# A change to a kernel

A Trainium2 kernel in raw Bass. Each change is traced through the code before it is run; then its result is given, and at the end why.

## The inputs

From the reference program:

~~~python
kernel_name = 'mk_macaron_d2_jaxref_r8_185e1e'
~~~

The reference program's inputs, by name, type and shape:

~~~text
L0_attn_x: float32 [16, 256, 128]
L0_attn_qkv_w: float32 [384, 128]
L0_attn_qkv_b: float32 [384]
L0_attn_out_w: float32 [128, 128]
L0_attn_out_b: float32 [128]
L0_attn_decay_alpha: float32 [16]
L0_ffn_router_w: float32 [160, 128]
L0_ffn_expert_bias: float32 [160]
L0_ffn_w_gate: float32 [160, 64, 128]
L0_ffn_w_down: float32 [160, 128, 64]
L0_ffn_w_gate_shared: float32 [64, 128]
L0_ffn_w_down_shared: float32 [128, 64]
L1_attn_Wq: float32 [128, 128]
L1_attn_bq: float32 [128]
L1_attn_Wk: float32 [128, 16]
L1_attn_bk: float32 [16]
L1_attn_Wv: float32 [128, 16]
L1_attn_bv: float32 [16]
L1_attn_Wo: float32 [128, 128]
L1_attn_bo: float32 [128]
L1_ffn_W1: float32 [512, 128]
L1_ffn_b1: float32 [512]
L1_ffn_W2: float32 [128, 512]
L1_ffn_b2: float32 [128]
L1_ffn_scale: float32 []
~~~

## The kernel

This version passes the check below. Parts that the changes do not touch are left out, as marked.

~~~python
from contextlib import ExitStack
import numpy as np
import concourse.bass as bass
from concourse import mybir
F32 = mybir.dt.float32
F16 = mybir.dt.float16
ALU = mybir.AluOpType
ACT = mybir.ActivationFunctionType
AX = mybir.AxisListType
P = 128
BATCHES, SEQ, D = 16, 256, 128
TILES = 4
BLK = TILES * P
BLOCKS = BATCHES * SEQ // BLK
NB = BLK // SEQ
QT = SEQ // P
HEADS, HD = 16, 8
HG = HEADS // 4
EXPERTS, INTER, TOPK = 160, 64, 8
# ... lines 20 to 22 left out
EG = SLOTS // GROUPS
PAIRS = EG // 2
CHUNKS = PAIRS * GROUPS
PAD = 16
W1KEYS = P + 2 * PAD
HF, HJ = 512, 4
EPS = 1e-5
NEG = -1e30
STAGES = 6
# ... lines 32 to 47 stand in the diff
        table[entry] = (at_col, width)
        at_col += width
    table["_all"] = (0, at_col)
def build(nc, x, params, consts, sel16, wmoe, out):
    x_v = x.rearrange("b s d -> (b s) d").rearrange("(i t p) d -> i p t d", p=P, t=TILES)
    out_v = out.rearrange("b s d -> (b s) d").rearrange("(i t p) d -> i p t d", p=P, t=TILES)
    with ExitStack() as ctx:
        def sb(name, shape, dt=F32):
            return ctx.enter_context(nc.sbuf_tensor(name, shape, dt))
        def sem(name):
            return ctx.enter_context(nc.semaphore(name))
        par = sb("par", [P, PARAMS["_all"][1]])
# ... lines 60 to 71 stand in the diff
        xs = sb("xs", [P, TILES, P])
        xout = sb("xout", [P, TILES, P])
        xn = sb("xn", [P, TILES, P])
        xT = sb("xT", [P, NB, SEQ + 2 * PAD])
        stats = sb("stats", [P, TILES, 6])
        mv = sb("mv", [P, TILES, 2])
        vare = sb("vare", [P, TILES])
# ... lines 79 to 86 stand in the diff
        comb16 = sb("comb16", [P, TILES * GROUPS, 2 * EG], F16)
        combT = sb("combT", [2 * EG, GROUPS, BLK], F16)
        shared = sb("shared", [P, 4, BLK])
# ... lines 90 to 108 stand in the diff
        hid = work[:, 0:4, :].rearrange("p (b r) (c q) -> p b (r c) q", b=NB, c=2)
        bank = [ctx.enter_context(nc.psum_tensor(f"bank{n}", [P, 512], F32)) for n in range(8)]
        b_xT = bank[0]
        def pc(name):
            a, w = PARAMS[name]
            return par[:, a:a + w]
        def cc(name, rows=P):
            a, w = CONSTS[name]
            return con[0:rows, a:a + w]
        ident = cc("ident")
# ... lines 119 to 121 left out
        params_in, consts_in, w_in = sem("params_in"), sem("consts_in"), [sem(f"w_in{r}") for r in range(3)]
        w_hi, w_lo = sem("w_hi"), sem("w_lo")
        setup_pool, setup_dve, setup_act, decay_ready = sem("setup_pool"), sem("setup_dve"), sem("setup_act"), sem("decay_ready")
        x_in, x_taken, out_ready, stored = sem("x_in"), sem("x_taken"), sem("out_ready"), sem("stored")
        dve_step, carried = sem("dve_step"), sem("carried")
        var_ready, rstd_ready = sem("var_ready"), sem("rstd_ready")
        xn_ready, xT_raw, xT_ready = sem("xn_ready"), sem("xT_raw"), sem("xT_ready")
        router_raw, logits_ready, probs_ready = sem("router_raw"), sem("logits_ready"), sem("probs_ready")
        x_split, comb_ready = sem("x_split"), sem("comb_ready")
        combT_raw, combT_ready = sem("combT_raw"), sem("combT_ready")
        gate_raw, spread_raw = sem("gate_raw"), sem("spread_raw")
        silu_done, weighted = sem("silu_done"), sem("weighted")
        h_hi, h_lo, h_used = sem("h_hi"), sem("h_lo"), sem("h_used")
# ... lines 135 to 143 stand in the diff
            return work[:].rearrange("p a b -> p (a b)")[:, r * 1024:r * 1024 + 2 * GROUPS * P]
        def piece(m, r, lo):
            return wm[:, m * 3 + r, lo:4 * GROUPS:2, :]
# ... lines 147 to 152 left out
        def _(sp):
            sp.dma_start(par[:], params).then_inc(params_in, 16)
            sp.dma_start(con[:], consts).then_inc(consts_in, 16)
            sp.dma_start(xin[:], x_v[0]).then_inc(x_in, 16)
# ... lines 157 to 163 stand in the diff
                    sp.wait_ge(w_hi, m * 3 + (r - 2))
                    sp.wait_ge(w_lo, m * 3 + (r - 2))
                    sp.dma_start(stage(r), wmoe[m * 3 + r]).then_inc(w_in[r], 16)
            with sp.Fori(0, BLOCKS - 1) as i:
                sp.wait_ge(x_taken, i + 1)
                sp.dma_start(xin[:], x_v[i + 1]).then_inc(x_in, 16)
                sp.wait_ge(out_ready, i + 1)
                sp.dma_start(out_v[i], xout[:]).then_inc(stored, 16)
            sp.wait_ge(out_ready, BLOCKS)
            sp.dma_start(out_v[BLOCKS - 1], xout[:]).then_inc(stored, 16)
            sp.wait_ge(stored, 16 * (BLOCKS + 1))
        @block.gpsimd
# ... lines 176 to 184 stand in the diff
            pool.wait_ge(setup_dve, 5)
            for h in range(HEADS):
                nc.gpsimd.tensor_scalar(decay_tab[:, h, :], cc("negdist"), alpha[:, 3, h:h + 1], None,
                                        ALU.mult).then_inc(decay_ready, 1)
            with pool.Fori(0, BLOCKS) as i:
                for s in range(STAGES):
                    pool.wait_ge(var_ready, i * STAGES + (s + 1))
                    nc.gpsimd.tensor_tensor(rstd[:], vare[:], cc("pow"), ALU.pow).then_inc(rstd_ready, 1)
        @block.tensor
# ... lines 194 to 200 stand in the diff
                def transposes(s):
                    pe.wait_ge(xn_ready, i * STAGES + (s + 1))
                    for t in range(TILES):
                        mm = nc.tensor.transpose(b_xT[:, t * P:(t + 1) * P], xn[:, t, :], ident)
                    mm.then_inc(xT_raw, 1)
                    pe.wait_ge(xT_ready, i * STAGES + (s + 1))
                def moe(s, u):
                    transposes(s)
                    for t in range(TILES):
                        mm = nc.tensor.matmul(bank[1 + t // 2][:, (t % 2) * 256:(t % 2) * 256 + EXPERTS],
                                              xT_tile(t), pc("router"), start=True, stop=True)
                    mm.then_inc(router_raw, 1)
                    pe.wait_ge(comb_ready, i * 2 + (u + 1))
                    for g in range(GROUPS):
                        dst = bank[4 + g // 2][:, (g % 2) * 256:(g % 2 + 1) * 256].bitcast(F16)
# ... lines 216 to 218 left out
                    mm.then_inc(combT_raw, 1)
# ... lines 220 to 256 left out
                    for t in range(TILES):
                        mm = nc.tensor.transpose(b_xT[:, t * P:(t + 1) * P], yT[:, t * P:(t + 1) * P], ident)
                    mm.then_inc(y_tok, 1)
                def attention(s, a):
                    transposes(s)
                    wq = pc("qk0" if a == 0 else "qk1")
                    p0 = a * N_PROJ[0]
                    for n in range(N_PROJ[a]):
                        if n >= 3:
# ... lines 266 to 346 stand in the diff
                    pe.wait_ge(attT_ready, i * 2 + (a + 1))
                    for t in range(TILES):
                        mm = nc.tensor.matmul(bank[2][:, t * P:(t + 1) * P], attT[:, t * P:(t + 1) * P],
                                              pc("o0" if a == 0 else "o1"), start=True, stop=True)
                    mm.then_inc(out_raw, 1)
                def ffn(s, u):
                    transposes(s)
                    for b in range(NB):
                        if b == 1:
                            pe.wait_ge(rank_ready, i * 4 + (2 * u + b))
                        rows = xn[:, b * QT, :]
                        nc.tensor.matmul(bank[1][0:4, 0:P], cc("selO1"), rows, start=True, stop=True)
                        nc.tensor.matmul(bank[1][0:4, P:2 * P], cc("selO2"), rows, start=True, stop=True)
                        nc.tensor.matmul(bank[2][0:4, :], cc("selE1"),
                                         rows.unsqueeze(1).broadcast_to([P, 4, P]), start=True, stop=True)
                        for r in range(HJ):
                            mm = nc.tensor.matmul(bank[3][0:4, r * P:(r + 1) * P], cc("selE2"),
                                                  rows.rearrange("p (q r) -> p r q", r=4)[:, r, :].unsqueeze(1)
                                                  .broadcast_to([P, 4, 32]), start=True, stop=True)
                        mm.then_inc(picked_raw, 1)
                    for b in range(NB):
# ... lines 368 to 373 left out
                        mm.then_inc(outer_raw, 1)
# ... lines 375 to 402 left out
        def _(act):
# ... lines 404 to 411 left out
            with act.Fori(0, BLOCKS) as i:
# ... lines 413 to 415 left out
                def moe(s, u):
# ... lines 417 to 422 left out
                    nc.scalar.copy(combT[:, 2, :], bank[5][0:2 * EG, 0:256].bitcast(F16)).then_inc(combT_ready, 1)
                    n0 = act.snap(i * (2 * CHUNKS) + u * CHUNKS)
                    def silu(n, g, first):
# ... lines 426 to 428 left out
                        nc.scalar.activation(work[:, g, :], bank[1 + g][:, :], ACT.Silu).then_inc(silu_done, 1)
                    def high(n, g, first):
# ... lines 431 to 433 left out
                        nc.scalar.copy(hh[:, g, :], work[:, 3 + g, :]).then_inc(h_hi, 1)
# ... lines 435 to 448 left out
                    with act.Fori(2, PAIRS) as j:
                        steady(j, False)
                    high(n0 + (CHUNKS - GROUPS), 2, False)
                    act.wait_ge(y_done(i, u)[0], y_done(i, u)[1])
# ... lines 453 to 459 stand in the diff
                            act.wait_ge(stacked, i * PROJ + (p0 + n - 1))
                        if n < HG:
                            bias = qb0s[:, n:n + 1] if a == 0 else pc("qb1")[:, n:n + 1]
                            scale = HD ** -0.5 if a == 0 else 1.0
                        else:
# ... lines 465 to 492 stand in the diff
                    copy_xT(s)
                    for b in range(NB):
                        for half in range(2):
                            act.wait_ge(hid_raw, i * 8 + (4 * u + 2 * b + half + 1))
                            for jj in range(2):
                                j = 2 * half + jj
                                ins = nc.scalar.activation(hid[:, b, j, :], bank[6 + half][:, jj * SEQ:(jj + 1) * SEQ],
                                                           ACT.Gelu, bias=pc("b1")[:, j:j + 1])
                            ins.then_inc(hid_ready, 1)
# ... lines 502 to 504 left out
                ffn(3, 0)
                attention(4, 1)
                ffn(5, 1)
        @block.vector
        def _(dve):
            dve.wait_ge(params_in, 16)
            dve.wait_ge(consts_in, 48)
            nc.vector.scalar_tensor_tensor(out=alpha[:, 0, :], in0=pc("decay"), scalar=-1.0, in1=pc("decay"),
# ... lines 513 to 522 stand in the diff
                                           op0=ALU.max, op1=ALU.add).then_inc(setup_dve, 1)
            with dve.Fori(0, PAIRS // 3) as m:
                for r in range(3):
                    dve.wait_ge(w_in[r], m * 16 + 16)
                    dve.wait_ge(w_hi, m * 3 + (r + 1))
                    nc.vector.tensor_tensor(piece(m, r, 1), stage(r).rearrange("p (c n) -> p c n", n=P),
# ... lines 529 to 535 stand in the diff
                steps = [0]
                def settle(ins, plain=False):
                    steps[0] += 1
                    ins.then_inc(dve_step, 1)
                    dve.wait_ge(dve_step, i * DVE_STEPS + steps[0])
                    if plain:
                        plain_wait()
                def plain_wait():
                    dve.sem_inc(carried, 1)
                def layer_norm(s):
                    for t in range(TILES):
                        ins = nc.vector.bn_stats(stats[:, t, :], xs[:, t, :])
                    settle(ins, plain=True)
                    for t in range(TILES):
                        ins = nc.vector.bn_aggr(mv[:, t, :], stats[:, t, :])
                    settle(ins)
                    nc.vector.tensor_scalar(vare[:], mv[:, :, 1], EPS, None, ALU.add).then_inc(var_ready, 1)
# ... lines 553 to 556 left out
                    ins.then_inc(xn_ready, 1)
                def moe(s, u):
# ... lines 559 to 592 left out
                    def weigh(n, g, first=False):
# ... lines 594 to 597 left out
                        nc.vector.tensor_tensor(work[:, 3 + g, :], work[:, g, :], spread_bank(g)[:, :],
                                                ALU.mult).then_inc(weighted, 1)
# ... lines 600 to 616 left out
                    low(n0 + (CHUNKS - GROUPS), 2)
                    dve.wait_ge(y_tok, i * 2 + (u + 1))
                    settle(nc.vector.scalar_tensor_tensor(out=xs[:], in0=tiles_of(b_xT), scalar=0.5, in1=xs[:],
# ... lines 620 to 626 stand in the diff
                            dve.wait_ge(stacked, i * PROJ + (p0 + n - 1))
                        dve.wait_ge(proj_copied, i * PROJ + (p0 + n + 1))
                        settle(nc.vector.tensor_copy(phi[:, :], pf[:, n % 2, :]))
                        if n < HG:
                            dst, mask = qst[:, n, :].rearrange("p (b q) -> p b q", b=NB), cc("mq")
                        elif a == 0:
                            dst, mask = kst0[:, n - HG, :, :], cc("mk")
                        else:
                            dst, mask = kst1[:, n - HG, :, PAD:PAD + SEQ], cc("mk")
                        nc.vector.scalar_tensor_tensor(
                            out=dst, in0=phi[:, :].rearrange("p (b q) -> p b q", b=NB), scalar=mask,
                            in1=pf[:, n % 2, :].rearrange("p (b q) -> p b q", b=NB),
                            op0=ALU.mult, op1=ALU.add).then_inc(stacked, 1)
                    dve.wait_ge(v_raw, i * 2 + (a + 1))
                    if a == 0:
                        for t in range(TILES):
                            ins = nc.vector.tensor_tensor(
# ... lines 644 to 695 stand in the diff
                                                   .broadcast_to([P, TILES, P]), ALU.add))
                def ffn(s, u):
                    layer_norm(s)
                    for b in range(NB):
                        dve.wait_ge(picked_raw, i * 4 + (2 * u + b + 1))
                        nc.vector.tensor_copy(odd[:, b, :], bank[1][0:4, 0:2 * P])
                        nc.vector.tensor_tensor(rank[:, b, 0, :].rearrange("p (j q) -> p j q", j=4),
                                                bank[2][0:4, :].rearrange("p (j q) -> p j q", j=4),
                                                cc("diag", 4).unsqueeze(2).broadcast_to([4, 4, P]), ALU.mult)
                        diag2 = cc("diag", 4).unsqueeze(2).broadcast_to([4, 4, 32])
                        for r in range(HJ):
                            ins = nc.vector.tensor_tensor(
                                rank[:, b, 1, r * P:(r + 1) * P].rearrange("p (j q) -> p j q", j=4),
                                bank[3][0:4, r * P:(r + 1) * P].rearrange("p (j q) -> p j q", j=4), diag2, ALU.mult)
                        ins.then_inc(rank_ready, 1)
                    for b in range(NB):
# ... lines 712 to 716 left out
                        ins.then_inc(weff_ready, 1)
# ... lines 718 to 739 left out
def lay_out(a):
# ... lines 741 to 750 left out
    values = {
        "router": np.asarray(a["L0_ffn_router_w"]).T, "ebias": rows(a["L0_ffn_expert_bias"]),
        "decay": rows(a["L0_attn_decay_alpha"]),
        "qk0": np.concatenate([stacks(qkv_wT[:, 0:D], heads), stacks(qkv_wT[:, D:2 * D], heads)], axis=1),
        "qb0": qkv_b[0:D][heads].T, "kb0": qkv_b[D:2 * D][heads].T,
        "v0": qkv_wT[:, 2 * D:], "vb0": rows(qkv_b[2 * D:]),
# ... lines 757 to 767 left out
        at, w = PARAMS[name]
# ... lines 769 to 776 left out
    wmoe = np.ascontiguousarray(np.stack([gate, down], axis=3)).reshape(PAIRS, P, 2 * GROUPS * P)
    return params, wmoe
def shape_constants():
    f = np.float32
    p = np.arange(P)
    values = {
        "ident": np.eye(P, dtype=f),
        "negdist": -np.abs(np.arange(3 * P)[None] - P - p[:, None]).astype(f),
        "band": np.where((np.arange(W1KEYS)[None] >= p[:, None]) & (np.arange(W1KEYS)[None] < p[:, None] + 2 * PAD),
# ... lines 786 to 793 stand in the diff
    for name, first in (("selE1", 1), ("selO1", 2), ("selE2", 9), ("selO2", 10)):
        values[name] = (p[:, None] == first + 2 * np.arange(4)[None]).astype(f)
    consts = np.zeros((P, CONSTS["_all"][1]), f)
    for name, v in values.items():
# ... lines 798 to 809 stand in the diff
    import concourse.bacc as _bacc
    from concourse import mybir as _mybir
    from concourse.bass_utils import run_bass_kernel_spmd as _run
    params, wmoe = lay_out(inputs)
    consts, sel16 = shape_constants()
    nc = _bacc.Bacc("TRN2", target_bir_lowering=False, num_devices=1)
    arrays = {"x": _np.ascontiguousarray(inputs["L0_attn_x"]), "params": params, "consts": consts,
              "sel16": sel16, "wmoe": wmoe}
# ... lines 818 to 823 left out
~~~

## The check

Each version is built for the chip and then run in the instruction-level simulator with its race detector on. The run must end, and the outputs must be finite and agree with the reference within bounds. A version can fail by a data race, a semaphore race, a deadlock, NaN or inf, wrong values, a read of memory that it has not written, or a refusal by the build. The simulator fills memory that was never written with NaN and refuses most reads of bytes that still belong to an earlier tile.

## Change 1, to the kernel above

~~~diff
--- before.py
+++ after.py
@@ -32,16 +32,23 @@
 N_PROJ = (2 * HG, HG + 2)
 PROJ = sum(N_PROJ)
 UNITS = NB * HEADS
-LAG = 4
-DVE_STEPS = 57
+GRP = 4
+NGRP = UNITS // GRP
+HDP = 32
+SEGS = (((P, 0, SEQ), (0, 0, SEQ)),
+        ((0, 0, P), (P, P - 2 * PAD, P + 2 * PAD), (SEQ + 2 * PAD - P, SEQ - 2 * PAD, 2 * PAD)))
+COLS = tuple(sum(n for _, _, n in segs) for segs in SEGS)
+LK, LV, LC, LB, LN = 5, 7, 11, 12, 13
+SLOTS_A = LN + (NGRP - 1) * GRP + 1
+DVE_STEPS = 69
 PARAMS = {}
 CONSTS = {}
 for table, entries in (
     (PARAMS, (("router", EXPERTS), ("ebias", EXPERTS), ("decay", HEADS), ("qk0", 8 * P), ("qb0", 4), ("kb0", 4),
               ("v0", P), ("vb0", P), ("o0", P), ("ob0", P), ("qk1", 6 * P), ("qb1", 4), ("kb1", 2), ("v1", 16),
               ("vb1", 16), ("o1", P), ("ob1", P), ("w1", HF), ("b1", HJ), ("w2", HF), ("b2", P), ("scale", 1))),
-    (CONSTS, (("ident", P), ("negdist", 3 * P), ("band", W1KEYS), ("mq", 1), ("mk", 1), ("validA", TILES),
-              ("validB", TILES), ("selE1", 4), ("selO1", 4), ("selE2", 4), ("selO2", 4), ("diag", 4),
+    (CONSTS, (("ident", P), ("negdist", 3 * P), ("band", W1KEYS), ("bandT", COLS[1]), ("mq", 1), ("mk", 1), ("valid", 3),
+              ("half", 2), ("selE1", 4), ("selO1", 4), ("selE2", 4), ("selO2", 4), ("diag", 4),
               ("pow", TILES)))):
     at_col = 0
     for entry, width in entries:
@@ -60,12 +67,12 @@
         con = sb("con", [P, CONSTS["_all"][1]])
         sel = sb("sel", [2 * EG, PAIRS, P], F16)
         ident16 = sb("ident16", [P, P], F16)
+        ones16 = sb("ones16", [P, P], F16)
         wm = sb("wm", [P, PAIRS, 4 * GROUPS, P], F16)
         work = sb("work", [P, 6, BLK])
         decay_tab = sb("decay_tab", [P, HEADS, 3 * P])
         alpha = sb("alpha", [P, 4, HEADS])
-        vbA = sb("vbA", [P, TILES, 16])
-        vbB = sb("vbB", [32, TILES, 16])
+        vb1t = sb("vb1t", [P, 3, 16])
         qb0s = sb("qb0s", [P, 4])
         b2h = sb("b2h", [P, P])
         xin = sb("xin", [P, TILES, P])
@@ -79,8 +86,9 @@
         rstd = sb("rstd", [P, TILES])
         xh = sb("xh", [P, BLK], F16)
         xl = sb("xl", [P, BLK], F16)
-        probs = sb("probs", [P, TILES, EXPERTS])
-        rep = sb("rep", [P, TILES, EXPERTS])
+        big = sb("big", [P, 4, BLK])
+        probs = big[:, 0:2, :].rearrange("p a n -> p (a n)")[:, 0:TILES * EXPERTS].rearrange("p (t e) -> p t e", t=TILES)
+        rep = big[:, 2:4, :].rearrange("p a n -> p (a n)")[:, 0:TILES * EXPERTS].rearrange("p (t e) -> p t e", t=TILES)
         m8 = sb("m8", [P, TILES, TOPK])
         wsum = sb("wsum", [P, 3, TILES])
         comb = sb("comb", [P, TILES, SLOTS])
@@ -90,19 +98,18 @@
         att = shared[:, 0, :].rearrange("p (t d) -> p t d", t=TILES)
         attT = shared[:, 1, :]
         yT = shared[:, 2, :]
-        big = sb("big", [P, 4, BLK])
         pf = big[:, 0:2, :]
-        pT = big[:, 2:4, :]
+        oT = big[:, 2:4, 0:SEQ]
         qst = sb("qst", [P, HG, BLK], F16)
         kst0 = sb("kst0", [P, HG, NB, SEQ], F16)
         hh = qst[:, 0:GROUPS, :]
         hl = kst0[:, 0:GROUPS, :, :].rearrange("p g b q -> p g (b q)")
         kst1 = sb("kst1", [P, 2, NB, SEQ + 2 * PAD], F16)
-        va0 = sb("va0", [P, TILES, HEADS, HD + 1])
-        va1 = sb("va1", [P, TILES, 2, HD + 1])
-        vb1 = sb("vb1", [32, TILES, 2, HD + 1])
-        nmax = sb("nmax", [P, 4, QT])
-        rden = sb("rden", [P, NB, 2 * HEADS])
+        va0 = sb("va0", [P, TILES, HEADS, HDP])
+        va1 = sb("va1", [P, NB, 3, 2, HDP])
+        nmax = sb("nmax", [P, 2, P])
+        nmaxT = sb("nmaxT", [P, 2, SEQ], F16)
+        rden = sb("rden", [P, 2, GRP * QT])
         odd = sb("odd", [4, NB, 2 * P])
         rank = shared[0:4, :, :].rearrange("p (b m) n -> p b m n", b=NB)
         weff = big[:, :, :].rearrange("p (b m) n -> p b m n", b=NB)
@@ -135,9 +142,11 @@
         y_raw, y_copied, y_tok = sem("y_raw"), sem("y_copied"), sem("y_tok")
         proj_raw, proj_copied, stacked = sem("proj_raw"), sem("proj_copied"), sem("stacked")
         v_raw, v_ready = sem("v_raw"), sem("v_ready")
-        scores_raw, biased, exp_done = sem("scores_raw"), sem("biased"), sem("exp_done")
-        pT_raw, pT_act, pT_dve, pv_done = sem("pT_raw"), sem("pT_act"), sem("pT_dve"), sem("pv_done")
-        att_ready, attT_raw, attT_ready, out_raw = sem("att_ready"), sem("attT_raw"), sem("attT_ready"), sem("out_raw")
+        scores_raw, maxed = sem("scores_raw"), sem("maxed")
+        nmaxT_raw, nmaxT_ready = sem("nmaxT_raw"), sem("nmaxT_ready")
+        keyside_raw, biased, exp_done = sem("keyside_raw"), sem("biased"), sem("exp_done")
+        pv_done, oT_ready, turned, divided = sem("pv_done"), sem("oT_ready"), sem("turned"), sem("divided")
+        attT_raw, attT_ready, out_raw = sem("attT_raw"), sem("attT_ready"), sem("out_raw")
         picked_raw, rank_ready, outer_raw, weff_ready = sem("picked_raw"), sem("rank_ready"), sem("outer_raw"), sem("weff_ready")
         hid_raw, hid_ready, down_raw = sem("hid_raw"), sem("hid_ready"), sem("down_raw")
         def stage(r):
@@ -157,7 +166,7 @@
             for r in range(3):
                 sp.dma_start(stage(r), wmoe[r]).then_inc(w_in[r], 16)
             sp.dma_start(sel[:], sel16[0:2 * EG, 0:PAIRS * P].rearrange("p (j m) -> p j m", m=P)).then_inc(consts_in, 16)
-            sp.dma_start(ident16[:], sel16[:, PAIRS * P:]).then_inc(consts_in, 16)
+            sp.dma_start(ident16[:], sel16[:, PAIRS * P:(PAIRS + 1) * P]).then_inc(consts_in, 16)
             assert PAIRS % 3 == 0
             with sp.Fori(1, PAIRS // 3) as m:
                 for r in range(3):
@@ -176,9 +185,13 @@
         def _(pool):
             nc.gpsimd.memset(xT[:], 0.0).then_inc(setup_pool, 1)
             nc.gpsimd.memset(kst1[:], 0.0).then_inc(setup_pool, 1)
-            nc.gpsimd.memset(va0[:], 1.0).then_inc(setup_pool, 1)
-            nc.gpsimd.memset(va1[:], 1.0).then_inc(setup_pool, 1)
-            nc.gpsimd.memset(vb1[:], 1.0).then_inc(setup_pool, 1)
+            nc.gpsimd.memset(va0[:], 0.0).then_inc(setup_pool, 1)
+            nc.gpsimd.memset(va1[:], 0.0).then_inc(setup_pool, 1)
+            nc.gpsimd.memset(nmax[:], 0.0).then_inc(setup_pool, 1)
+            nc.gpsimd.memset(ones16[:], 1.0).then_inc(setup_pool, 1)
+            pool.wait_ge(setup_pool, 4)
+            nc.gpsimd.memset(va0[:, :, :, HD:HD + 1], 1.0).then_inc(setup_pool, 1)
+            nc.gpsimd.memset(va1[:, :, :, :, HD:HD + 1], 1.0).then_inc(setup_pool, 1)
             nc.gpsimd.memset(comb[:, :, EXPERTS:EXPERTS + 1], 1.0).then_inc(setup_pool, 1)
             nc.gpsimd.memset(comb[:, :, EXPERTS + 1:], 0.0).then_inc(setup_pool, 1)
             pool.wait_ge(consts_in, 48)
@@ -194,7 +207,7 @@
         def _(pe):
             pe.wait_ge(consts_in, 48)
             pe.wait_ge(params_in, 16)
-            pe.wait_ge(setup_pool, 7)
+            pe.wait_ge(setup_pool, 10)
             pe.wait_ge(w_hi, PAIRS)
             pe.wait_ge(w_lo, PAIRS)
             with pe.Fori(0, BLOCKS) as i:
@@ -266,81 +279,90 @@
                             pe.wait_ge(proj_copied, i * PROJ + (p0 + n - 2))
                         nc.tensor.matmul(bank[1 + n % 3][:, :], wq[:, n * P:(n + 1) * P], xT_mid,
                                          start=True, stop=True).then_inc(proj_raw, 1)
-                    for t in range(TILES):
-                        if a == 0:
+                    if a == 0:
+                        for t in range(TILES):
                             mm = nc.tensor.matmul(bank[7][:, t * P:(t + 1) * P], xT_tile(t), pc("v0"),
                                                   start=True, stop=True)
-                        else:
-                            b, w0 = t // QT, (t % QT) * P
-                            nc.tensor.matmul(bank[7][:, t * 16:(t + 1) * 16], xT[:, b, w0:w0 + P], pc("v1"),
-                                             start=True, stop=True)
-                            mm = nc.tensor.matmul(bank[7][0:32, 64 + t * 16:64 + (t + 1) * 16],
-                                                  xT[:, b, w0 + P:w0 + W1KEYS], pc("v1"), start=True, stop=True)
+                    else:
+                        for b in range(NB):
+                            for g, (key0, _, _) in enumerate(SEGS[1]):
+                                c = (b * 3 + g) * 16
+                                mm = nc.tensor.matmul(bank[7][:, c:c + 16], xT[:, b, key0:key0 + P], pc("v1"),
+                                                      start=True, stop=True)
                     mm.then_inc(v_raw, 1)
-                    u0 = a * UNITS
-                    def scores(n):
+                    u0, g0 = a * UNITS, a * NGRP
+                    def query_side(n):
                         b, h = n // HEADS, n % HEADS
                         rows = slice(32 * (h % 4), 32 * (h % 4) + 32)
-                        if n >= 4:
-                            pe.wait_ge(biased, i * (2 * UNITS) + (u0 + n - 3))
+                        if n >= 2:
+                            pe.wait_ge(maxed, i * (2 * UNITS) + (u0 + n - 1))
                         for qt in range(QT):
                             lhs = qst[rows, h // 4, b * SEQ + qt * P:b * SEQ + (qt + 1) * P]
                             if a == 0:
                                 rhs, keys = kst0[rows, h // 4, b, :], SEQ
                             else:
                                 rhs, keys = kst1[rows, h // 8, b, qt * P:qt * P + W1KEYS], W1KEYS
-                            mm = nc.tensor.matmul(bank[1 + h % 4][:, qt * 256:qt * 256 + keys], lhs, rhs,
+                            mm = nc.tensor.matmul(bank[1 + n % 2][:, qt * 256:qt * 256 + keys], lhs, rhs,
                                                   start=True, stop=True)
                         mm.then_inc(scores_raw, 1)
-                    def probs_T(n):
+                    def turn_maxima(k):
+                        pe.wait_ge(maxed, i * (2 * UNITS) + (u0 + GRP * (k + 1)))
+                        if k >= 1:
+                            pe.wait_ge(nmaxT_ready, i * (2 * NGRP) + (g0 + k))
+                        nc.tensor.transpose(bank[7][:, 0:P], nmax[:, k % 2, :], ident).then_inc(nmaxT_raw, 1)
+                    def key_side(n):
+                        b, h = n // HEADS, n % HEADS
+                        rows = slice(32 * (h % 4), 32 * (h % 4) + 32)
+                        if n % GRP == 0:
+                            pe.wait_ge(nmaxT_ready, i * (2 * NGRP) + (g0 + n // GRP + 1))
+                        if n >= 2:
+                            pe.wait_ge(biased, i * (2 * UNITS) + (u0 + n - 1))
+                        c = 0
+                        for g, (key0, q0, nq) in enumerate(SEGS[a]):
+                            dst = bank[3 + n % 2][:, c:c + nq]
+                            keys = kst0[rows, h // 4, b, key0:key0 + P] if a == 0 else                                 kst1[rows, h // 8, b, key0:key0 + P]
+                            nc.tensor.matmul(dst, ones16[rows, :], nmaxT[rows, n // GRP % 2, q0:q0 + nq],
+                                             start=(g == 0), stop=False, skip_group_check=True)
+                            mm = nc.tensor.matmul(dst, keys, qst[rows, h // 4, b * SEQ + q0:b * SEQ + q0 + nq],
+                                                  start=False, stop=True, skip_group_check=True)
+                            c += nq
+                        mm.then_inc(keyside_raw, 1)
+                    def values(n):
+                        b, h, k = n // HEADS, n % HEADS, n // GRP
                         pe.wait_ge(exp_done, i * (2 * UNITS) + (u0 + n + 1))
-                        if n >= 2:
-                            wait_pT(n - 2)
-                        dst, src = bank[5 + n % 2], work[:, 3 + n % 3, :]
+                        if n % GRP == 0 and k >= 2:
+                            pe.wait_ge(oT_ready, i * (2 * NGRP) + (g0 + k - 1))
+                        r, c = HDP * (n % GRP), 0
+                        for g, (key0, q0, nq) in enumerate(SEGS[a]):
+                            v = va0[:, b * QT + key0 // P, h, :] if a == 0 else va1[:, b, g, h // 8, :]
+                            mm = nc.tensor.matmul(bank[5 + k % 2][r:r + HDP, q0:q0 + nq], v,
+                                                  work[:, 2 + n % 2, c:c + nq], start=(g == 0),
+                                                  stop=(g == len(SEGS[a]) - 1), skip_group_check=True)
+                            c += nq
+                        mm.then_inc(pv_done, 1)
+                    def turn_back(k):
+                        pe.wait_ge(oT_ready, i * (2 * NGRP) + (g0 + k + 1))
+                        if k >= 1:
+                            pe.wait_ge(divided, i * (2 * NGRP) + (g0 + k))
                         for qt in range(QT):
-                            nc.tensor.transpose(dst[:, qt * P:(qt + 1) * P], src[:, qt * 256:qt * 256 + P], ident)
-                        for qt in range(QT):
-                            if a == 0:
-                                mm = nc.tensor.transpose(dst[:, (2 + qt) * P:(3 + qt) * P],
-                                                         src[:, qt * 256 + P:qt * 256 + 2 * P], ident)
-                            else:
-                                mm = nc.tensor.transpose(dst[0:32, (2 + qt) * P:(3 + qt) * P],
-                                                         src[:, qt * 256 + P:qt * 256 + W1KEYS], ident)
-                        mm.then_inc(pT_raw, 1)
-                    def wait_pT(n):
-                        pe.wait_ge(pT_act if n % 2 == 0 else pT_dve, i * UNITS + (u0 // 2 + n // 2 + 1))
-                    def values(n):
-                        b, h = n // HEADS, n % HEADS
-                        wait_pT(n)
-                        o = bank[0 if b == 0 else 7]
-                        for qt in range(QT):
-                            t = b * QT + qt
-                            dst = o[:, (qt * HEADS + h) * 9:(qt * HEADS + h) * 9 + 9]
-                            first = pT[:, n % 2, qt * P:(qt + 1) * P]
-                            if a == 0:
-                                second = pT[:, n % 2, (2 + qt) * P:(3 + qt) * P]
-                                nc.tensor.matmul(dst, first, va0[:, b * QT, h, :], start=True, stop=False)
-                                mm = nc.tensor.matmul(dst, second, va0[:, b * QT + 1, h, :], start=False, stop=True)
-                            else:
-                                second = pT[0:32, n % 2, (2 + qt) * P:(3 + qt) * P]
-                                nc.tensor.matmul(dst, first, va1[:, t, h // 8, :], start=True, stop=False)
-                                mm = nc.tensor.matmul(dst, second, vb1[:, t, h // 8, :], start=False, stop=True)
-                        mm.then_inc(pv_done, 1)
+                            mm = nc.tensor.transpose(bank[0][:, qt * P:(qt + 1) * P],
+                                                     oT[:, k % 2, qt * P:(qt + 1) * P], ident)
+                        mm.then_inc(turned, 1)
                     pe.wait_ge(stacked, i * PROJ + (p0 + N_PROJ[a]))
-                    for k in range(UNITS // 4 + 1):
-                        if k < UNITS // 4:
-                            for hh_ in range(4):
-                                scores(4 * k + hh_)
-                        if k == 1:
+                    for slot in range(SLOTS_A):
+                        if slot < UNITS:
+                            query_side(slot)
+                        if slot == 1:
                             pe.wait_ge(v_ready, i * 2 + (a + 1))
-                        if k >= 1:
-                            for hh_ in range(4):
-                                n = 4 * (k - 1) + hh_
-                                probs_T(n)
-                                if n >= 1:
-                                    values(n - 1)
-                    values(UNITS - 1)
-                    pe.wait_ge(att_ready, i * 2 + (a + 1))
+                        if slot % GRP == 0 and 1 <= slot // GRP <= NGRP:
+                            turn_maxima(slot // GRP - 1)
+                        if 0 <= slot - LK < UNITS:
+                            key_side(slot - LK)
+                        if 0 <= slot - LV < UNITS:
+                            values(slot - LV)
+                        if (slot - LB) % GRP == 0 and 0 <= (slot - LB) // GRP < NGRP:
+                            turn_back((slot - LB) // GRP)
+                    pe.wait_ge(divided, i * (2 * NGRP) + (g0 + NGRP))
                     for t in range(TILES):
                         mm = nc.tensor.transpose(bank[1][:, t * P:(t + 1) * P], att[:, t, :], ident)
                     mm.then_inc(attT_raw, 1)
@@ -453,7 +475,7 @@
                     nc.scalar.copy(yT[:, :], bank[6][:, :]).then_inc(y_copied, 1)
                 def attention(s, a):
                     copy_xT(s)
-                    p0, u0 = a * N_PROJ[0], a * UNITS
+                    p0, u0, g0 = a * N_PROJ[0], a * UNITS, a * NGRP
                     for n in range(N_PROJ[a]):
                         act.wait_ge(proj_raw, i * PROJ + (p0 + n + 1))
                         if n >= 2:
@@ -465,28 +487,30 @@
                             bias, scale = pc("kb0" if a == 0 else "kb1")[:, n - HG:n - HG + 1], 1.0
                         nc.scalar.activation(pf[:, n % 2, :], bank[1 + n % 3][:, :], ACT.Identity,
                                              bias=bias, scale=scale).then_inc(proj_copied, 1)
-                    keys = SEQ if a == 0 else W1KEYS
+                    def spread_maxima(k):
+                        act.wait_ge(nmaxT_raw, i * (2 * NGRP) + (g0 + k + 1))
+                        for qt in range(QT):
+                            ins = nc.scalar.mul(nmaxT[:, k % 2, qt * P:(qt + 1) * P], bank[7][:, 0:P],
+                                                cc("half")[:, qt:qt + 1])
+                        ins.then_inc(nmaxT_ready, 1)
                     def exponent(n):
                         act.wait_ge(biased, i * (2 * UNITS) + (u0 + n + 1))
-                        if n >= 3:
-                            act.wait_ge(pT_raw, i * (2 * UNITS) + (u0 + n - 2))
-                        for qt in range(QT):
-                            ins = nc.scalar.activation(work[:, 3 + n % 3, qt * 256:qt * 256 + keys],
-                                                       work[:, n % 3, qt * 256:qt * 256 + keys], ACT.Exp,
-                                                       bias=nmax[:, n % 4, qt:qt + 1], scale=-1.0)
-                        ins.then_inc(exp_done, 1)
-                    def copy_pT(n):
-                        act.wait_ge(pT_raw, i * (2 * UNITS) + (u0 + n + 1))
-                        if a == 0:
-                            nc.scalar.copy(pT[:, 0, :], bank[5][:, :]).then_inc(pT_act, 1)
-                        else:
-                            nc.scalar.copy(pT[:, 0, 0:2 * P], bank[5][:, 0:2 * P])
-                            nc.scalar.copy(pT[0:32, 0, 2 * P:], bank[5][0:32, 2 * P:]).then_inc(pT_act, 1)
-                    for n in range(UNITS + LAG):
-                        if n < UNITS:
-                            exponent(n)
-                        if n >= LAG and n % 2 == 0:
-                            copy_pT(n - LAG)
+                        if n >= 2:
+                            act.wait_ge(pv_done, i * (2 * UNITS) + (u0 + n - 1))
+                        nc.scalar.activation(work[:, 2 + n % 2, 0:COLS[a]], work[:, n % 2, 0:COLS[a]],
+                                             ACT.Exp).then_inc(exp_done, 1)
+                    def copy_oT(k):
+                        act.wait_ge(pv_done, i * (2 * UNITS) + (u0 + GRP * (k + 1)))
+                        if k >= 2:
+                            act.wait_ge(turned, i * (2 * NGRP) + (g0 + k - 1))
+                        nc.scalar.copy(oT[:, k % 2, :], bank[5 + k % 2][:, 0:SEQ]).then_inc(oT_ready, 1)
+                    for slot in range(SLOTS_A):
+                        if slot % GRP == 0 and 1 <= slot // GRP <= NGRP:
+                            spread_maxima(slot // GRP - 1)
+                        if 0 <= slot - LK < UNITS:
+                            exponent(slot - LK)
+                        if (slot - LC) % GRP == 0 and 0 <= (slot - LC) // GRP < NGRP:
+                            copy_oT((slot - LC) // GRP)
                     act.wait_ge(attT_raw, i * 2 + (a + 1))
                     nc.scalar.copy(attT[:, :], bank[1][:, :]).then_inc(attT_ready, 1)
                 def ffn(s, u):
@@ -513,10 +537,8 @@
                                            op0=ALU.mult, op1=ALU.max).then_inc(setup_dve, 1)
             nc.vector.tensor_scalar(qb0s[:], pc("qb0"), HD ** -0.5, None, ALU.mult).then_inc(setup_dve, 1)
             nc.vector.tensor_scalar(b2h[:], pc("b2"), 0.5, None, ALU.mult).then_inc(setup_dve, 1)
-            nc.vector.tensor_tensor(vbA[:], pc("vb1").unsqueeze(1).broadcast_to([P, TILES, 16]),
-                                    cc("validA").unsqueeze(2).broadcast_to([P, TILES, 16]), ALU.mult)
-            nc.vector.tensor_tensor(vbB[:], pc("vb1")[0:32].unsqueeze(1).broadcast_to([32, TILES, 16]),
-                                    cc("validB", 32).unsqueeze(2).broadcast_to([32, TILES, 16]),
+            nc.vector.tensor_tensor(vb1t[:], pc("vb1").unsqueeze(1).broadcast_to([P, 3, 16]),
+                                    cc("valid").unsqueeze(2).broadcast_to([P, 3, 16]),
                                     ALU.mult).then_inc(setup_dve, 1)
             dve.wait_ge(setup_act, 2)
             nc.vector.scalar_tensor_tensor(out=alpha[:, 3, :], in0=pc("decay"), scalar=0.0, in1=alpha[:, 2, :],
@@ -529,7 +551,7 @@
                                             piece(m, r, 0), ALU.subtract).then_inc(w_lo, 1)
             nc.vector.memset(xout[:], 0.0).then_inc(stored, 16)
             dve.wait_ge(stored, 16)
-            dve.wait_ge(setup_pool, 7)
+            dve.wait_ge(setup_pool, 10)
             dve.wait_ge(setup_dve, 5)
             dve.wait_ge(decay_ready, HEADS)
             with dve.Fori(0, BLOCKS) as i:
@@ -620,7 +642,7 @@
                                                           op0=ALU.mult, op1=ALU.add))
                 def attention(s, a):
                     layer_norm(s)
-                    p0, u0 = a * N_PROJ[0], a * UNITS
+                    p0, u0, g0 = a * N_PROJ[0], a * UNITS, a * NGRP
                     for n in range(N_PROJ[a]):
                         phi = (xh, xl)[n % 2]
                         if n >= 2:
@@ -644,52 +666,62 @@
                                 va0[:, t, :, 0:HD], bank[7][:, t * P:(t + 1) * P].rearrange("p (h d) -> p h d", d=HD),
                                 pc("vb0").rearrange("p (h d) -> p h d", d=HD), ALU.add)
                     else:
-                        nc.vector.tensor_tensor(
-                            va1[:].rearrange("p t k e -> p (t k) e")[:, :, 0:HD],
-                            bank[7][:, 0:64].rearrange("p (c d) -> p c d", d=HD),
-                            vbA[:].rearrange("p t (k d) -> p (t k) d", d=HD), ALU.add)
-                        ins = nc.vector.tensor_tensor(
-                            vb1[:].rearrange("p t k e -> p (t k) e")[:, :, 0:HD],
-                            bank[7][0:32, 64:128].rearrange("p (c d) -> p c d", d=HD),
-                            vbB[:].rearrange("p t (k d) -> p (t k) d", d=HD), ALU.add)
+                        for b in range(NB):
+                            ins = nc.vector.tensor_tensor(
+                                va1[:, b, :, :, :].rearrange("p g k e -> p (g k) e")[:, :, 0:HD],
+                                bank[7][:, b * 48:(b + 1) * 48].rearrange("p (c d) -> p c d", d=HD),
+                                vb1t[:].rearrange("p g (k d) -> p (g k) d", d=HD), ALU.add)
                     ins.then_inc(v_ready, 1)
-                    def bias_scores(n):
-                        h = n % HEADS
+                    def maximum(n):
+                        h, k = n % HEADS, n // GRP
+                        if n >= 2:
+                            dve.wait_ge(maxed, i * (2 * UNITS) + (u0 + n - 1))
                         dve.wait_ge(scores_raw, i * (2 * UNITS) + (u0 + n + 1))
-                        if n >= 3:
-                            dve.wait_ge(exp_done, i * (2 * UNITS) + (u0 + n - 2))
                         plain_wait()
                         for qt in range(QT):
                             if a == 0:
                                 keys, table = SEQ, decay_tab[:, h, (1 - qt) * P:(3 - qt) * P]
                             else:
                                 keys, table = W1KEYS, cc("band")
+                            c = 32 * (n % GRP) + qt
                             ins = nc.vector.tensor_tensor_reduce(
-                                out=work[:, n % 3, qt * 256:qt * 256 + keys],
-                                in0=bank[1 + h % 4][:, qt * 256:qt * 256 + keys], in1=table,
+                                out=work[:, 4 + n % 2, qt * 256:qt * 256 + keys],
+                                in0=bank[1 + n % 2][:, qt * 256:qt * 256 + keys], in1=table,
                                 scale=-1.0, scalar=3e38, op0=ALU.add, op1=ALU.min,
-                                accum_out=nmax[:, n % 4, qt:qt + 1])
+                                accum_out=nmax[:, k % 2, c:c + 1])
+                        ins.then_inc(maxed, 1)
+                    def add_bias(n):
+                        h = n % HEADS
+                        if n >= 2:
+                            dve.wait_ge(exp_done, i * (2 * UNITS) + (u0 + n - 1))
+                        dve.wait_ge(keyside_raw, i * (2 * UNITS) + (u0 + n + 1))
+                        if a == 0:
+                            for g in range(2):
+                                ins = nc.vector.tensor_tensor(work[:, n % 2, g * SEQ:(g + 1) * SEQ],
+                                                              bank[3 + n % 2][:, g * SEQ:(g + 1) * SEQ],
+                                                              decay_tab[:, h, g * P:g * P + SEQ], ALU.add)
+                        else:
+                            ins = nc.vector.tensor_tensor(work[:, n % 2, 0:COLS[1]], bank[3 + n % 2][:, 0:COLS[1]],
+                                                          cc("bandT"), ALU.add)
                         ins.then_inc(biased, 1)
-                    def copy_pT(n):
-                        dve.wait_ge(pT_raw, i * (2 * UNITS) + (u0 + n + 1))
-                        if a == 0:
-                            nc.vector.tensor_copy(pT[:, 1, :], bank[6][:, :]).then_inc(pT_dve, 1)
-                        else:
-                            nc.vector.tensor_copy(pT[:, 1, 0:2 * P], bank[6][:, 0:2 * P])
-                            nc.vector.tensor_copy(pT[0:32, 1, 2 * P:], bank[6][0:32, 2 * P:]).then_inc(pT_dve, 1)
-                    for n in range(UNITS + LAG):
-                        if n < UNITS:
-                            bias_scores(n)
-                        if n >= LAG and n % 2 == 1:
-                            copy_pT(n - LAG)
-                    for b in range(NB):
-                        dve.wait_ge(pv_done, i * (2 * UNITS) + (u0 + (b + 1) * HEADS))
-                        o = bank[0 if b == 0 else 7][:, 0:2 * HEADS * 9].rearrange("p (c e) -> p c e", e=9)
-                        settle(nc.vector.reciprocal(rden[:, b, :], o[:, :, HD]))
-                        ins = nc.vector.tensor_tensor(
-                            att[:, b * QT:(b + 1) * QT, :].rearrange("p t (h d) -> p (t h) d", d=HD),
-                            o[:, :, 0:HD], rden[:, b, :].unsqueeze(2).broadcast_to([P, 2 * HEADS, HD]), ALU.mult)
-                    ins.then_inc(att_ready, 1)
+                    def divide(k):
+                        b, hg = k // HG, k % HG
+                        dve.wait_ge(turned, i * (2 * NGRP) + (g0 + k + 1))
+                        o = bank[0][:, 0:SEQ].rearrange("p (c e) -> p c e", e=HDP)
+                        settle(nc.vector.reciprocal(rden[:, k % 2, :], o[:, :, HD]))
+                        o4 = bank[0][:, 0:SEQ].rearrange("p (t h e) -> p t h e", t=QT, e=HDP)[:, :, :, 0:HD]
+                        r4 = rden[:, k % 2, :].rearrange("p (t h) -> p t h", t=QT).unsqueeze(3) \
+                            .broadcast_to([P, QT, GRP, HD])
+                        nc.vector.tensor_tensor(
+                            att[:, b * QT:(b + 1) * QT, hg * GRP * HD:(hg + 1) * GRP * HD]
+                            .rearrange("p t (h d) -> p t h d", d=HD), o4, r4, ALU.mult).then_inc(divided, 1)
+                    for slot in range(SLOTS_A):
+                        if slot < UNITS:
+                            maximum(slot)
+                        if 0 <= slot - LK < UNITS:
+                            add_bias(slot - LK)
+                        if (slot - LN) % GRP == 0 and 0 <= (slot - LN) // GRP < NGRP:
+                            divide((slot - LN) // GRP)
                     dve.wait_ge(out_raw, i * 2 + (a + 1))
                     settle(nc.vector.tensor_tensor(xs[:], tiles_of(bank[2]), xs[:], ALU.add))
                     settle(nc.vector.tensor_tensor(xs[:], xs[:], pc("ob0" if a == 0 else "ob1").unsqueeze(1)
@@ -786,8 +818,12 @@
                          0.0, NEG).astype(f),
         "mq": np.where(p % 32 >= 16, -1.0, 0.0).astype(f)[:, None],
         "mk": np.where(p % 16 >= 8, -1.0, 0.0).astype(f)[:, None],
-        "validA": np.stack([(p >= PAD) | (t % QT > 0) for t in range(TILES)], 1).astype(f),
-        "validB": np.stack([(p < PAD) | (t % QT < QT - 1) for t in range(TILES)], 1).astype(f),
+        "bandT": np.concatenate([np.where((k0 + p[:, None] >= q0 + np.arange(nq)[None])
+                                          & (k0 + p[:, None] < q0 + np.arange(nq)[None] + 2 * PAD)
+                                          & (k0 + p[:, None] >= floor), 0.0, NEG)
+                                 for (k0, q0, nq), floor in zip(SEGS[1], (0, P, SEQ))], 1).astype(f),
+        "valid": np.stack([(k0 + p >= PAD) & (k0 + p < PAD + SEQ) for k0, _, _ in SEGS[1]], 1).astype(f),
+        "half": (p[:, None] % QT == np.arange(QT)[None]).astype(f),
         "pow": np.full((P, TILES), -0.5, f),
         "diag": (p[:, None] == np.arange(4)[None]).astype(f),
     }
@@ -798,12 +834,12 @@
         at, w = CONSTS[name]
         assert v.shape == (P, w), (name, v.shape)
         consts[:, at:at + w] = v
-    sel16 = np.zeros((P, PAIRS * P + P), np.float16)
+    sel16 = np.zeros((P, (PAIRS + 1) * P), np.float16)
     for j in range(PAIRS):
         for m in range(P):
             sel16[2 * j + m // INTER, j * P + m] = 1
             sel16[EG + 2 * j + m // INTER, j * P + m] = 1
-    sel16[:, PAIRS * P:] = np.eye(P)
+    sel16[:, PAIRS * P:(PAIRS + 1) * P] = np.eye(P)
     return consts, sel16
 def kernel(**inputs):
     import numpy as _np
~~~

### Trace

1. The hunks in order.
 - Constants: `LAG` goes. `GRP`, `NGRP`, `HDP`, `SEGS`, `COLS`, lags and `SLOTS_A` arrive, and `DVE_STEPS` goes 57 to 69. `CONSTS` gains `bandT`, `valid`, `half`.
 - Buffers: `ones16`, `vb1t`, `nmaxT` are new. `va0`, `va1`, `nmax`, `rden` are reshaped. `probs`/`rep` move into `big`, and `oT` replaces `pT` in `big[:, 2:4]`.
 - Semaphores: `maxed`, `nmaxT_*`, `keyside_raw`, `oT_ready`, `turned`, `divided` replace the pT ones and `att_ready`.
 - Sync: the `ident16` slice is bounded explicitly.
 - Pool: memsets change and ten `setup_pool` increments result.
 - PE: `query_side` (banks 1,2), `turn_maxima` (7), `key_side` (3,4), `values` (5,6), `turn_back` (0).
 - ACT: `spread_maxima`, `exponent`, `copy_oT`.
 - DVE: value bias, `maximum`, `add_bias`, `divide`.
 - Host: new constant tables.

2. Counts. `UNITS` = 2·16 = 32, `NGRP` = 8. Each attention settled 2 reciprocals and now settles 8, so two attentions add 12 and 57+12 = 69. `SLOTS_A` = 13+28+1 = 42, and the last `divide(7)` falls in slot 41. Pool increments: xT, kst1, va0, va1, nmax, ones16, two column memsets, two comb memsets = 10, matching both `wait_ge(setup_pool, 10)`. `pool.wait_ge(setup_pool, 4)` covers the first four, all from one engine in order; the fifth and sixth only follow them. The column memsets therefore come after the zero fills.

3. Space. `GROUPS` is taken as 3 and `SLOTS` as 162 from `3 + g` and `PAIRS % 3`; their lines are left out. Bytes per partition: par 16396, con 1023·4 = 4092, sel 6912, ident16+ones16 512, wm 82944, work 12288, decay_tab 24576, alpha 256, vb1t/qb0s/b2h 720, four x buffers 8192, xT 2304, small statistics 160, xh/xl 2048, big 8192, m8/wsum 176, comb/comb16/combT 8256, shared 8192, qst/kst0/kst1 10496, va0 8192, va1 1536, nmax/nmaxT 2048, rden 64, odd 2048. The sum is 210600. Usable space is about 208 KiB = 212992, per the Trainium skill's SBUF page. It fits with about 2.3 KB, less a little padding.

4. Does the maximum reach the right rows? `c = 32 * (n % GRP) + qt`, so after the transpose row 32j+qt holds −max of unit j's query tile qt. `half` keeps rows of parity qt; other rows of the block are zero from the `nmax` memset. `ones16[rows, :]` sums 32 rows, giving −max[q] for each key. 16 is a multiple of 4, so n%4 = h%4 and `rows` picks the right unit. The fp16 rounding of the maximum cancels between numerator and denominator.

5. `key_side` accumulation. For a=0 the first matmul has `start=True` and clears the bank's bits. Segment 1 writes columns 256:512 with clear bits, overwrites, then adds. For a=1 the columns are 128+160+32 = 320, disjoint. By the Trainium skill's PSUM page, `first_mm` clears the bits of the whole bank on the quadrants that the matmul writes, here all four, and a later clear-bit write overwrites, so one start suffices.

6. Bias tables. `negdist` column c gives |c−128−p|; distance q−key0−p needs c = q+128−key0. Segment 0 (key0=128) uses c=q and segment 1 uses c=q+128: `g * P:g * P + SEQ` agrees. For a=1, queries 0..127 see keys 0..127; queries 96..255 see 128..255; queries 224..255 see 160..287 with floor 256. Query 97 needs key 128 and gets it from segment 1; query 225 needs 256 and gets it from segment 2. No key is counted twice, because of `floor`.

7. `values`. Rows r = 32·(n%4) are full quadrants, so `start` touches only that quadrant. For a=1 the writes 0:128, 96:256, 224:256 cover 0..255; in the second write columns 96..127 add and 128.. overwrite, and the third write adds. `va0`/`va1` columns 9..31 are zero and column 8 is one, so `copy_oT` reads all 128 rows written.

8. Slot order. At slot s PE issues query(s), turn, key(s−5), values(s−7), turn_back. Slot 0: query(0) alone. Slot 4: query(4), then `turn_maxima(0)` needs `maxed` 4 from DVE slot 3. Slot 5: key(0) needs `spread_maxima(0)`, ACT slot 4. Slot 7: values(0) needs exponent(0), ACT slot 5. Slot 12: turn_back(0) needs `copy_oT(0)`, ACT slot 11, which needs values(3), PE slot 10. Middle slot 20: turn_maxima(4), key(15), values(13), turn_back(2) needs divide(1), DVE slot 17. Last: values(31) at 38, copy 39, turn_back(7) 40, divide 41. Exponent(n) needs values(n−2) in the same slot, which needs exponent(n−2) two slots back. No cycle appears.

9. Is `nmax[k%2]` overwritten early? `maximum(4k+8)` waits for `scores_raw` of query(4k+8), issued after turn_maxima(k) at slot 4k+4, and MATMULs complete in program order (TensorE page). `nmaxT[k%2]` is rewritten after turn_maxima(k) at slot 4k+4, while the last reader, key(4k−5), sits at slot 4k. Both are ordered.

10. Other reuse. `work[n%2]` is guarded by `exp_done`, `work[2+n%2]` by `pv_done`, the scratch `work[4+n%2]` by `maxed`. Banks 1/2 are guarded by `maxed`, 3/4 by `biased`, 5/6 by `oT_ready`, 0 by `divided`, 7 by `nmaxT_ready` and first by `v_ready` in slot 1. Different row tiles never meet in a bank: key(n) and key(n−2) are parted by `biased`. At the phase start, `stacked` implies every projection copy is done.

11. `big` sharing. `probs`/`rep` are live only in moe; `pf`, `oT`, `weff` belong to other stages. The stage chain xs → xn → xT orders them. The left-out moe lines are not judged.

12. `divide`: (t, h, e) with t=2, h=4, e=32 fits 256 columns; k//4 gives b and k%4 the head group; column 8 is the denominator. `rden` is settled before the multiply.

13. Operands. ACT reads `half` after PE, which waited for `consts_in`. Each DVE instruction has at most one PSUM input. The output start partitions 32/64/96 are legal column tiles. `va1` memset has at most four free dims, and `nc.scalar.mul` with a [P,1] scale is an activation scale. The host shapes (P,320), (P,3), (P,2) match `CONSTS`.

14. No fault was found. The riskiest new access is the partial-start accumulation in banks 3 to 6, closed by `start=(g == 0)` over full quadrants; next is the narrow SBUF margin. The version is forecast to pass.

Verdict before the run: it passes the check (chance of passing: 79 in 100).

### Result

The version passed the check.

## Why change 1 passed

A near version failed with a data race:

~~~text
PsumBankConflict: PSUM bank conflict (core 0): PE WRITE(bank4) and the earlier PE WRITE(bank4) both use PSUM bank 4, partitions 0-31, and nothing orders them: the earlier instruction is PE instruction #627 and engine PE is only synchronized with PE instructions through #618. PSUM collision: two Tensor Engine matmuls from different row tiles (stationary operands at SBUF partitions 0 and 32, tiling mode 32x128) write the same PSUM bank quadrant (partitions 0-127 and 0-127) without ordering. The PE array runs different row tiles of one tiling mode concurrently; on trn2 this is NRT error 1004 (PSUM_COLLISION) at 4 or more fp32 columns per matmul and silently wrong sums at 1-2 columns.
[cut]
~~~

From that version to this one (the hunks that bear on the fault; 7 others are left out):

~~~diff
--- before.py
+++ after.py
@@ -68,5 +68,5 @@
         sel = sb("sel", [2 * EG, PAIRS, P], F16)
         ident16 = sb("ident16", [P, P], F16)
-        sel_max = sb("sel_max", [GRP * QT, GRP, P], F16)
+        ones16 = sb("ones16", [P, P], F16)
         wm = sb("wm", [P, PAIRS, 4 * GROUPS, P], F16)
         work = sb("work", [P, 6, BLK])
@@ -108,6 +108,6 @@
         va0 = sb("va0", [P, TILES, HEADS, HDP])
         va1 = sb("va1", [P, NB, 3, 2, HDP])
-        nmax = sb("nmax", [P, 2, GRP * QT])
-        nmaxT = sb("nmaxT", [GRP * QT, 2, SEQ], F16)
+        nmax = sb("nmax", [P, 2, P])
+        nmaxT = sb("nmaxT", [P, 2, SEQ], F16)
         rden = sb("rden", [P, 2, GRP * QT])
         odd = sb("odd", [4, NB, 2 * P])
@@ -190,4 +188,6 @@
             nc.gpsimd.memset(va0[:], 0.0).then_inc(setup_pool, 1)
             nc.gpsimd.memset(va1[:], 0.0).then_inc(setup_pool, 1)
+            nc.gpsimd.memset(nmax[:], 0.0).then_inc(setup_pool, 1)
+            nc.gpsimd.memset(ones16[:], 1.0).then_inc(setup_pool, 1)
             pool.wait_ge(setup_pool, 4)
             nc.gpsimd.memset(va0[:, :, :, HD:HD + 1], 1.0).then_inc(setup_pool, 1)
@@ -310,5 +310,5 @@
                         if k >= 1:
                             pe.wait_ge(nmaxT_ready, i * (2 * NGRP) + (g0 + k))
-                        nc.tensor.transpose(bank[7][0:GRP * QT, 0:P], nmax[:, k % 2, :], ident).then_inc(nmaxT_raw, 1)
+                        nc.tensor.transpose(bank[7][:, 0:P], nmax[:, k % 2, :], ident).then_inc(nmaxT_raw, 1)
                     def key_side(n):
                         b, h = n // HEADS, n % HEADS
@@ -322,5 +322,5 @@
                             dst = bank[3 + n % 2][:, c:c + nq]
                             keys = kst0[rows, h // 4, b, key0:key0 + P] if a == 0 else                                 kst1[rows, h // 8, b, key0:key0 + P]
-                            nc.tensor.matmul(dst, sel_max[:, n % GRP, :], nmaxT[:, n // GRP % 2, q0:q0 + nq],
+                            nc.tensor.matmul(dst, ones16[rows, :], nmaxT[rows, n // GRP % 2, q0:q0 + nq],
                                              start=(g == 0), stop=False, skip_group_check=True)
                             mm = nc.tensor.matmul(dst, keys, qst[rows, h // 4, b * SEQ + q0:b * SEQ + q0 + nq],
@@ -491,6 +491,6 @@
                         act.wait_ge(nmaxT_raw, i * (2 * NGRP) + (g0 + k + 1))
                         for qt in range(QT):
-                            ins = nc.scalar.mul(nmaxT[:, k % 2, qt * P:(qt + 1) * P], bank[7][0:GRP * QT, 0:P],
-                                                cc("half", GRP * QT)[:, qt:qt + 1])
+                            ins = nc.scalar.mul(nmaxT[:, k % 2, qt * P:(qt + 1) * P], bank[7][:, 0:P],
+                                                cc("half")[:, qt:qt + 1])
                         ins.then_inc(nmaxT_ready, 1)
                     def exponent(n):
@@ -684,5 +684,5 @@
                             else:
                                 keys, table = W1KEYS, cc("band")
-                            c = n % GRP * QT + qt
+                            c = 32 * (n % GRP) + qt
                             ins = nc.vector.tensor_tensor_reduce(
                                 out=work[:, 4 + n % 2, qt * 256:qt * 256 + keys],
~~~

The easiest place to break was `key_side`: two accumulating matmuls write the same `dst` in `bank[3 + n % 2]` with no wait between them. One spreads the negated maximum, the other adds the scores. The keys sit at `rows = slice(32 * (h % 4), 32 * (h % 4) + 32)`. Here the maxima sit there too: `ones16[rows, :]` with `nmaxT[rows, ...]` puts them there: one row tile, whose writes land in order.

The near version used `sel_max[:, n % GRP, :]`, stored at partitions 0 to 7. With `h % 4 == 1` its stationary operand starts at partition 0 and the keys at 32, in bank 4. That matches the message's "SBUF partitions 0 and 32"; the pair is likely two matmuls of unit 1, which issues two for each segment, since unit 0 keeps both at 0.

Feeding all four row positions needs `c = 32 * (n % GRP) + qt`, the 128-wide `nmax` and its zero memset.

The rule is in the message and on the PSUM page: different row tiles of one tiling mode may not write one bank and quadrant unordered. Program order alone does not cover them. In `key_side`, units that share a bank are parted by `biased`.

On a chip. No chip run of this version is shown, and a pass in the simulator leaves that open.

The trace in hindsight. The forecast was right. Step 10 came nearest, asking whether different row tiles meet in a bank, but it answered only for units n and n−2. The pair inside one unit was never put as a question. Step 4 gives the fact that closes it, `ones16[rows, :]`, but uses it only for the sum over 32 rows and to pick the unit. Step 14 ranked partial-start accumulation as the main risk instead.

Step 6 has a sign wrong: `negdist` holds −|c−128−p|, which leaves the column match as it is. The space sum of 210600 recounts, yet rests on a guessed `GROUPS` of 3 and `SLOTS` of 162. Step 11 left the moe lines open. The pass settles the narrow space margin, by the build, and, for the simulator, the slot order.

To carry over. When a change accumulates two products of one tiling mode into one PSUM bank and quadrant with operands of fewer than 128 rows, check that both stationary operands start at the same SBUF row tile for every loop index, or that a wait or an explicit drain parts them.
